# A change to a kernel

A Trainium2 kernel in raw Bass. Each change is traced through the code before it is run; then its result is given, and at the end why.

## The inputs

From the reference program:

~~~python
kernel_name = 'mk_audio_tower_d1_tok_audfeat512_r4_4b8731'
~~~

The reference program's inputs, by name, type and shape:

~~~text
x: float32 [32, 375, 128]
L0_tok_W: float32 [128, 128]
L0_tok_b: float32 [128]
L0_attn_Wu: float32 [384, 128]
L0_attn_bu: float32 [384]
L0_attn_Wv: float32 [384, 128]
L0_attn_bv: float32 [384]
L0_attn_Wo: float32 [128, 384]
L0_attn_bo: float32 [128]
L0_attn_Wp: float32 [128, 1]
L0_attn_bp: float32 [128]
L0_attn_Wl: float32 [3, 128, 128]
L0_attn_bl: float32 [3, 128]
L0_attn_Wr: float32 [384, 128]
L0_attn_br: float32 [384]
L0_ffn_Wg: float32 [128, 8]
L0_ffn_bg: float32 [8]
L0_ffn_W1: float32 [8, 128, 512]
L0_ffn_b1: float32 [8, 512]
L0_ffn_W2: float32 [8, 512, 128]
L0_ffn_b2: float32 [8, 128]
~~~

## The kernel

This version passes the check below. Parts that the changes do not touch are left out, as marked.

~~~python
from contextlib import ExitStack
import concourse.bass as bass
from concourse import mybir
F32 = mybir.dt.float32
F32R = mybir.dt.float32r
I32 = mybir.dt.int32
U32 = mybir.dt.uint32
ALU = mybir.AluOpType
ACT = mybir.ActivationFunctionType
P = 128
B, L, D = 32, 375, 128
K = 128
LO = L - K + 1
HALF = LO // 2
NB = 2
TOK = NB * LO
T = B // NB
PAIRS = T // 2
CH = 384
MC = CH // P
NE, FF = 8, 512
FC = FF // P
GROUPS = TOK // HALF
LN_EPS = 1e-5
SKEW = LO + HALF
LAGS = 512
Q = 64
QG = 4
GR = CH // QG
IT, GI = NE, GR // NE
M_TOK, M_L0, M_R, M_UVG, M_O, M_END = 0, 128, 512, 896, 1672, 2056
UVG = 2 * CH + NE
# ... lines 33 to 39 stand in the diff
    comb_dram = nc.dram_tensor("comb_dram", [2, NE * GROUPS, HALF], F32).ap()
    with ExitStack() as ctx:
        def sem(name):
            return ctx.enter_context(nc.semaphore(name))
        def in_sbuf(stack):
            return lambda name, shape, dt=F32: stack.enter_context(nc.sbuf_tensor(name, shape, dt))
        bank = [ctx.enter_context(nc.psum_tensor(f"bank{i}", [P, 512], F32)) for i in range(8)]
        sb = in_sbuf(ctx)
        mat_sb = sb("mat_sb", [P, M_END])
        col_sb = sb("col_sb", [P, C_END])
        row_sb = sb("row_sb", [1, UVG])
        centre = sb("centre", [P, P])
        mean_mat = sb("mean_mat", [P, P])
        ident = sb("ident", [P, P])
        row_mean = sb("row_mean", [1, P])
        eps_col = sb("eps_col", [P, 1])
        iota_e = sb("iota_e", [P, GROUPS, NE])
        uvg_hi = sb("uvg_hi", [P, UVG], F32R)
        uvg_lo = sb("uvg_lo", [P, UVG], F32R)
        lag_stack = ExitStack()
        lb = in_sbuf(lag_stack)
        idx_i = lb("idx_i", [P, LAGS], I32)
# ... lines 62 to 68 stand in the diff
        featT = lb("featT", [P, B])
        coef = lb("coef", [P, 3, B])
# ... lines 71 to 76 stand in the diff
        early = ExitStack()
        eb = in_sbuf(early)
        V = eb("V", [HALF, 2, CH, B])
        first = ExitStack()
        fb = in_sbuf(first)
# ... lines 82 to 103 stand in the diff
        skew = [hb(f"skew{r}", [P, QG, Q + Q + SKEW]) for r in range(TR)]
        ot = [hb(f"ot{q}", [P, 4, LO]) for q in range(3)]
        vst = [hb(f"vst{q}", [HALF, 2, 16, B]) for q in range(3)]
        w1_raw = hb("w1_raw", [P, FF])
        b1_raw = hb("b1_raw", [1, FF])
        third.close()
        early.close()
        w2_hi = sb("w2_hi", [P, NE, FF], F32R)
        w2_lo = sb("w2_lo", [P, NE, FF], F32R)
        uu = [sb(f"uu{s}", [P, MC, TOK]) for s in range(2)]
        oo = [sb(f"oo{s}", [P, MC, TOK]) for s in range(2)]
# ... lines 115 to 123 left out
        lg = sb("lg", [HALF, GROUPS, NE])
        top = sb("top", [HALF, GROUPS, 8])
        topi = sb("topi", [HALF, GROUPS, 8], U32)
        topf = sb("topf", [HALF, GROUPS, 8])
        turn = sb("turn", [P, 1])
        gap = sb("gap", [HALF, GROUPS])
        ed = sb("ed", [HALF, GROUPS])
        es = sb("es", [HALF, GROUPS])
        pr = sb("pr", [HALF, 2, GROUPS])
        oh = sb("oh", [HALF, 2, GROUPS, NE])
        comb = sb("comb", [HALF, NE, GROUPS])
        cT = sb("cT", [NE * GROUPS, HALF])
        cb = [sb(f"cb{s}", [P, NE, TOK]) for s in range(2)]
        staging = ExitStack()
        w2_raw = [in_sbuf(staging)(f"w2_raw{k}", [P, FF]) for k in range(2)]
        staging.close()
# ... lines 140 to 142 left out
        scaled = [sb(f"scaled{r}", [P, TOK]) for r in range(2)]
        acc = [sb(f"acc{s}", [P, TOK]) for s in range(2)]
        mats_in, cols_in, feat_in = sem("mats_in"), sem("cols_in"), sem("feat_in")
        consts = sem("consts")
        iota_done = sem("iota_done")
# ... lines 148 to 153 stand in the diff
        conv_steps, conv_done = sem("conv_steps"), sem("conv_done")
        h_done, xc_done, sq_done, var_done = sem("h_done"), sem("xc_done"), sem("sq_done"), sem("var_done")
        ln_done, y0_done, ys_done = sem("ln_done"), sem("y0_done"), sem("ys_done")
# ... lines 157 to 163 stand in the diff
        v_staged = sem("v_staged")
        toep_mm, toep_out, skew_ready = sem("toep_mm"), sem("toep_out"), sem("skew_ready")
        o_stored = [sem(f"o_stored{q}") for q in range(3)]
        w1_in, w1_mm, w1_hi_done, w1_lo_done = (sem(n) for n in ("w1_in", "w1_mm", "w1_hi_done", "w1_lo_done"))
        w2_in = [sem(f"w2_in{k}") for k in range(2)]
        w2_hi_done, w2_lo_done = sem("w2_hi_done"), sem("w2_lo_done")
        uoh_in = [sem(f"uoh_in{s}") for s in range(2)]
        y_done, att_done, h2_done = sem("y_done"), sem("att_done"), sem("h2_done")
        xc2, sq2_done, var2, ln2, y0s, yss = (sem(n) for n in ("xc2", "sq2_done", "var2", "ln2", "y0s", "yss"))
        nt2_done, w2s, xn2_done, hi2, lo2 = (sem(n) for n in ("nt2_done", "w2s", "xn2_done", "hi2", "lo2"))
        gate_mm, gate_steps, gap_exp, comb_done, combT, cT_done = (
            sem(n) for n in ("gate_mm", "gate_steps", "gap_exp", "comb_done", "combT", "cT_done"))
        comb_stored = [sem(f"comb_stored{s}") for s in range(2)]
        cb_in = [sem(f"cb_in{s}") for s in range(2)]
# ... lines 178 to 184 stand in the diff
            return col_sb[:, c:c + 1]
        block = ctx.enter_context(nc.Block())
# ... lines 187 to 193 stand in the diff
            sp.dma_start(mat_sb[:], mats).then_inc(mats_in, 16)
            sp.dma_start(col_sb[:], cols).then_inc(cols_in, 16)
            sp.dma_start(row_sb[:], rows).then_inc(cols_in, 16)
# ... lines 197 to 236 stand in the diff
                dst = skew[r][0:Q, :, Q:Q + width] if r % 2 == 0 else skew[r][Q:P, :, 0:width]
                src = bass.AP(lag_dram.tensor, lag_dram.offset + QG * g * LAGS, [[1, Q], [LAGS, QG], [1, width]])
                sp.dma_start(dst, src).then_inc(skew_in[r], 16)
            def load_w1(e):
                sp.dma_start(w1_raw[:], w1[:, bass.ds(e, 1)].rearrange("p a n -> p (a n)")).then_inc(w1_in, 16)
                sp.dma_start(b1_raw[:], b1[bass.ds(e, 1), :]).then_inc(w1_in, 16)
# ... lines 243 to 249 stand in the diff
            def toeplitz(i, more):
                for q in range(3):
                    for r in range(TR):
                        if more or q < 2:
                            g = GI * i + 4 * q + r
                            sp.wait_ge(toep_mm, g + 1)
                            load_skew(g + TR, r)
                    sp.wait_ge(toep_out, EV_CR + GI * i + 4 * q + 4)
                    sp.dma_start(o_groups[bass.ds(3 * i + q, 1)].rearrange("a p q l -> (a p) q l"), ot[q][:]
                                 ).then_inc(o_stored[q], 16)
                if more:
                    sp.wait_ge(w1_mm, i + 1)
                    load_w1(i + 1)
            with sp.Fori(0, IT - 1) as i:
# ... lines 264 to 267 left out
            for q in range(3):
                sp.wait_ge(o_stored[q], DMA_CR + 16 * IT)
            def load_uoh(t, s):
                sp.dma_start(uu[s][:], u_dram[bass.ds(t, 1)].rearrange("a p m n -> (a p) m n")).then_inc(uoh_in[s], 16)
                for c in range(MC):
                    sp.dma_start(oo[s][:, c].rearrange("p (b l) -> p b l", b=NB),
                                 o_dram[P * c:P * c + P, bass.ds(NB * t, NB), :]).then_inc(uoh_in[s], 16)
                sp.dma_start(hh[s][:], h_dram[bass.ds(t, 1)].rearrange("a p n -> (a p) n")).then_inc(uoh_in[s], 16)
# ... lines 276 to 289 left out
            def tiles(i, prep_last, load):
                for s in range(2):
# ... lines 292 to 299 left out
                    sp.dma_start(out[:, bass.ds(t, 1), :].rearrange("p a n -> p (a n)"), acc[s][:]
                                 ).then_inc(out_stored[s], 16)
            tiles(0, True, True)
            with sp.Fori(1, PAIRS - 1) as i:
                tiles(i, True, True)
            tiles(PAIRS - 1, False, False)
            for s in range(2):
# ... lines 307 to 312 stand in the diff
            pool.memset(ident[:], 0.0).then_inc(consts, 1)
            pool.wait_ge(consts, 4)
            pool.affine_select(out=centre[:], in_=centre[:], compare_op=ALU.not_equal, fill=1.0 - 1.0 / D,
                               base=0, pattern=[[-1, P]], channel_multiplier=1).then_inc(consts, 1)
            pool.affine_select(out=ident[:], in_=ident[:], compare_op=ALU.not_equal, fill=1.0,
# ... lines 318 to 323 stand in the diff
                    if not first:
                        pool.wait_ge(toep_mm, GI * i + 4 * q + 4 - GI)
                    pool.tensor_copy(vst[q][:], V[:, :, bass.ds(48 * i + 16 * q, 16), :]).then_inc(v_staged, 1)
            stage_v(0, True)
            with pool.Fori(1, IT) as i:
                stage_v(i, False)
            def gated(t, s, i):
                pool.wait_ge(uoh_in[s], 80 * (i + 1))
                pool.tensor_tensor(uu[s][:], uu[s][:], oo[s][:], ALU.mult).then_inc(y_done, 1)
            def experts(t, s, i, more, first):
                for e in range(NE):
# ... lines 335 to 342 left out
                    pool.tensor_tensor(acc[s][:], src[:], scaled[e % 2][:], ALU.add).then_inc(added, 1)
                    if e == 4 and more:
# ... lines 345 to 349 left out
            with pool.Fori(1, PAIRS - 1) as i:
                for s in range(2):
                    experts(2 * i + s, s, i, True, False)
            for s in range(2):
                experts(T - 2 + s, s, PAIRS - 1, False, False)
        @block.tensor
        def _(pe):
            def split_product(ps, w_hi_, w_lo_, a_hi, a_lo, start, stop):
# ... lines 358 to 421 stand in the diff
                        pe.wait_ge(w1_in, 32 * i + 32)
                        pe.wait_ge(w1_lo_done, i + W_CR)
                        pe.matmul(bank[4][:], centre[:], w1_raw[:], start=True, stop=False)
                        pe.matmul(bank[4][:], row_mean[:], b1_raw[:], start=False, stop=True).then_inc(w1_mm, 1)
                    pe.wait_ge(skew_ready, GI * i + r + 1)
# ... lines 427 to 429 left out
                    ps = bank[r % 4]
                    for k in range(2):
                        for c in range(QG):
                            mm = pe.matmul(ps[32 * c:32 * c + 32, 0:LO],
                                           vst[r // 4][:, k, QG * (r % 4) + c, :],
                                           skew[r % TR][0:HALF, c, Q + HALF * k:Q + HALF * k + LO],
                                           start=k == 0, stop=k == 1, skip_group_check=True)
                    mm.then_inc(toep_mm, 1)
            with pe.Fori(0, IT) as i:
                toeplitz(i)
            pe.wait_ge(toep_out, EV_CR + GR)
            pe.wait_ge(w1_lo_done, W_CR + NE)
            UP, DOWN, ATT, XC = bank[0:4], bank[4:6], bank[6], bank[7]
# ... lines 443 to 449 left out
            def prep_xc(t, s):
# ... lines 451 to 453 left out
                pe.matmul(XC[:, 0:TOK], centre[:], h2[s][:], start=True, stop=True).then_inc(xc2, 1)
            def prep_var(t):
                pe.wait_ge(sq2_done, t + 1)
                pe.matmul(ATT[:, 0:TOK], mean_mat[:], sq2[:], start=True, stop=True).then_inc(var2, 1)
            def prep_gate(t, s):
# ... lines 459 to 461 left out
                for q in range(GROUPS):
                    th = hl3[s][:, 0, HALF * q:HALF * q + HALF]
                    tl = hl3[s][:, 1, HALF * q:HALF * q + HALF]
                    ps = ATT[0:HALF, NE * q:NE * q + NE]
# ... lines 466 to 469 left out
            def prep_turn(t):
                pe.wait_ge(comb_done, t + 1)
                pe.transpose(ATT[0:NE * GROUPS, 64:64 + HALF], comb[:].rearrange("p e g -> p (e g)"),
                             ident[0:HALF, 0:HALF]).then_inc(combT, 1)
# ... lines 474 to 516 left out
            with pe.Fori(1, PAIRS - 1) as i:
                for s in range(2):
                    tile(2 * i + s, s)
            tile(T - 2, 0)
            tile(T - 1, 1, prep=False)
            for k in range(NE * FC - LAG, NE * FC):
# ... lines 523 to 594 stand in the diff
                        act.wait_ge(o_stored[r // 4], 16 * i + DMA_CR)
                    act.wait_ge(toep_mm, GI * i + r + 1)
                    act.activation(ot[r // 4][:, r % 4, ::-1], bank[r % 4][:, 0:LO], ACT.Copy).then_inc(toep_out, 1)
                    if r == GI // 2:
                        act.wait_ge(w1_mm, i + 1)
                        act.activation(w1_hi[:, bass.ds(i, 1)].rearrange("p a n -> p (a n)"), bank[4][:], ACT.Copy
                                       ).then_inc(w1_hi_done, 1)
            with act.Fori(0, IT) as i:
                toeplitz(i)
            for e in range(NE):
                act.wait_ge(w2_in[e % 2], 16 * (e // 2) + 16)
                act.activation(w2_hi[:, e], w2_raw[e % 2][:], ACT.Copy).then_inc(w2_hi_done, 1)
            ATT, XC = bank[6], bank[7]
            def prep_sq(t):
                act.wait_ge(xc2, t + 1)
                act.activation(sq2[:], XC[:, 0:TOK], ACT.Square).then_inc(sq2_done, 1)
            def prep_rstd(t):
                act.wait_ge(var2, t + 1)
                act.activation(lnv2[:], ATT[:, 0:TOK], ACT.Ln, bias=eps_col[:]).then_inc(ln2, 1)
                act.wait_ge(ln2, t + 1)
                if not (isinstance(t, int) and t < 1):
                    act.wait_ge(xn2_done, t)
                act.activation(y02[:], lnv2[:], ACT.Exp, scale=-0.5).then_inc(y0s, 1)
                act.wait_ge(y0s, t + 1)
                act.activation(ys2[:], y02[:], ACT.Square).then_inc(yss, 1)
            def prep_hi(t, s):
                act.wait_ge(xn2_done, t + 1)
                if not (isinstance(t, int) and t < 2):
                    act.wait_ge(up_mm, NE * FC * (t - 1))
                act.activation(hl3[s][:, 0], xn2[:], ACT.Copy, bias=1.0).then_inc(hi2, 1)
# ... lines 625 to 627 left out
            def tile(t, s, prep):
                for k in range(NE * FC):
# ... lines 630 to 635 left out
                            prep_hi(t + 1, 1 - s)
                        if k == 23:
                            prep_exp(t + 1)
                    j = NE * FC * t + k
                    act.wait_ge(up_mm, j + 1)
# ... lines 641 to 646 stand in the diff
            prep_exp(0)
            tile(0, 0, True)
            tile(1, 1, True)
            with act.Fori(1, PAIRS - 1) as i:
                for s in range(2):
                    tile(2 * i + s, s, True)
            tile(T - 2, 0, True)
            tile(T - 1, 1, False)
        @block.vector
        def _(dve):
            dve.sem_inc(xn_done, XN_CR)
            dve.sem_inc(w1_lo_done, W_CR)
            dve.memset(eps_col[:], LN_EPS)
            dve.wait_ge(cols_in, 32)
            dve.tensor_scalar(tok_bias[:], col(C_TOKB), 0.1, -3.0, ALU.mult, ALU.add).then_inc(coef_steps, 1)
            dve.wait_ge(iota_done, 2)
            dve.tensor_copy(idx_f[:], idx_i[:]).then_inc(iota_done, 1)
# ... lines 664 to 670 left out
            dve.wait_ge(tau_done, 1)
            tau = coef[:, 0]
            step(dve.tensor_tensor(pw[:, 1], tau, tau, ALU.mult))
            step(dve.tensor_scalar(den[:, 0], tau, 1.0, None, ALU.add))
            for j in range(1, 7):
                step(dve.scalar_tensor_tensor(den[:, j], pw[:, j], 1.0, den[:, j - 1], ALU.add, ALU.mult))
                step(dve.tensor_tensor(pw[:, j + 1], pw[:, j], pw[:, j], ALU.mult))
            step(dve.tensor_scalar(coef[:, 1], pw[:, 7], -1.0, None, ALU.mult))
            step(dve.reciprocal(coef[:, 2], den[:, 6]))
# ... lines 680 to 693 stand in the diff
                    t = 2 * i + s
                    dve.wait_ge(x_in[s], 16 * i + 16)
                    dve.wait_ge(h_done, 2 * t + 2)
                    dve.tensor_copy(tn[s][:], coef[:, :, bass.ds(NB * t, NB)]).then_inc(conv_steps, 1)
                    for b in range(NB):
                        if b == 0:
                            dve.wait_ge(conv_steps, 5 * t + 1)
                        dve.scalar_tensor_tensor(ee[s][:, b], xt[s][:, b, 0:LO - 1], tn[s][:, 1, b:b + 1],
                                                 xt[s][:, b, K:L], ALU.mult, ALU.add).then_inc(conv_steps, 1)
                        dve.tensor_tensor_scan(sc[s][:, b, 0:K], tn[s][:, 0, b:b + 1].to_broadcast([P, K]),
                                               xt[s][:, b, 0:K], 0.0, ALU.mult, ALU.add).then_inc(conv_steps, 1)
                    for b in range(NB):
                        dve.wait_ge(conv_steps, 5 * t + 3 + 2 * b)
# ... lines 707 to 734 stand in the diff
                    dve.wait_ge(skew_in[r % TR], 16 * (3 * i + r // TR) + 16)
                    if r % 2 == 0:
                        ins = dve.tensor_copy(b[Q:P, :, Q:Q + SKEW], b[0:Q, :, 2 * Q:2 * Q + SKEW])
                    else:
                        ins = dve.tensor_copy(b[0:Q, :, Q:Q + SKEW], b[Q:P, :, 0:SKEW])
                    ins.then_inc(skew_ready, 1)
                    if r == GI // 2 + 2:
                        dve.wait_ge(w1_hi_done, i + 1)
                        w = bass.ds(i, 1)
                        dve.tensor_tensor(w1_lo[:, w].rearrange("p a n -> p (a n)"), bank[4][:],
                                          w1_hi[:, w].rearrange("p a n -> p (a n)").bitcast(F32), ALU.subtract
                                          ).then_inc(w1_lo_done, 1)
            with dve.Fori(0, IT) as i:
# ... lines 748 to 752 left out
            ATT, XC = bank[6], bank[7]
# ... lines 754 to 760 left out
            def prep_nt(t):
                dve.wait_ge(yss, t + 1)
                dve.scalar_tensor_tensor(nt2[:], ATT[:, 0:TOK], LN_EPS, ys2[:], ALU.add, ALU.mult).then_inc(nt2_done, 1)
            def prep_w(t):
                dve.wait_ge(nt2_done, t + 1)
                dve.scalar_tensor_tensor(nt2[:], nt2[:], -3.0, y02[:], ALU.add, ALU.mult).then_inc(w2s, 1)
            def prep_xn(t):
# ... lines 768 to 770 left out
                dve.scalar_tensor_tensor(xn2[:], XC[:, 0:TOK], -0.5, nt2[:], ALU.mult, ALU.mult).then_inc(xn2_done, 1)
# ... lines 772 to 776 left out
            route_steps, top_steps = sem("route_steps"), sem("top_steps")
# ... lines 778 to 785 left out
            def prep_index(t):
                dve.wait_ge(top_steps, 8 * t + GROUPS)
# ... lines 788 to 791 left out
            def prep_comb(t):
# ... lines 793 to 798 left out
                dve.tensor_scalar(es[:], ed[:], 1.0, None, ALU.add).then_inc(route_steps, 1)
# ... lines 800 to 802 left out
                dve.tensor_tensor(pr[:, 1], ed[:], pr[:, 0], ALU.mult).then_inc(route_steps, 1)
                for j in range(2):
                    dve.tensor_tensor(oh[:, j], iota_e[0:HALF], bc(topf[:, :, j]), ALU.is_equal).then_inc(route_steps, 1)
                dve.wait_ge(route_steps, S * t + 6)
                for j in range(2):
                    dve.tensor_tensor(oh[:, j], oh[:, j], bc(pr[:, j]), ALU.mult).then_inc(route_steps, 1)
# ... lines 809 to 811 left out
                dve.tensor_tensor(comb[:].rearrange("p e g -> p g e"), oh[:, 0], oh[:, 1], ALU.add).then_inc(comb_done, 1)
            def prep_turn(t):
                dve.wait_ge(combT, t + 1)
                dve.tensor_copy(cT[:], ATT[0:NE * GROUPS, 64:64 + HALF]).then_inc(cT_done, 1)
            def scale(t, e, s, i):
# ... lines 817 to 820 left out
                dve.scalar_tensor_tensor(scaled[e % 2][:], bank[4 + e % 2][:, 0:TOK], col(C_B2 + e), cb[s][:, e],
                                         ALU.add, ALU.mult).then_inc(scaled_done, 1)
# ... lines 823 to 909 left out
~~~

## The check

Each version is built for the chip and then run in the instruction-level simulator with its race detector on. The run must end, and the outputs must be finite and agree with the reference within bounds. A version can fail by a data race, a semaphore race, a deadlock, NaN or inf, wrong values, a read of memory that it has not written, or a refusal by the build. The simulator fills memory that was never written with NaN and refuses most reads of bytes that still belong to an earlier tile. The race detector takes semaphore waits and drains, with what follows from them, as order. Queue order serves between TensorE's matmuls and transposes, except in the row-tile case below; on another engine it does not order a compute instruction's write after an earlier compute instruction's read, whatever the distance. It also counts as data races, when nothing orders them, two engines on one PSUM bank and 32-partition quadrant, reads included; two matmuls from different row tiles of one tiling mode into one bank and quadrant; and two Pool instructions in which different Q7 cores both read or both write the same 16 partitions, the cores being counted from each operand's start partition. A wait on an engine's compute instruction covers its earlier compute instructions. Most reads of SBUF or PSUM bytes last written under another tensor's name are refused, padding included.

## Change 1, to the kernel above

~~~diff
--- before.py
+++ after.py
@@ -33,7 +33,6 @@
 C_TOKB, C_WP, C_BP, C_BL, C_BR, C_BO, C_B2, C_END = 0, 1, 2, 3, 6, 9, 10, 18
 def build(nc, x, feat, mats, cols, rows, b1, w1, w2, out):
     h_dram = nc.dram_tensor("h_dram", [T, P, TOK], F32).ap()
-    xn_dram = nc.dram_tensor("xn_dram", [T, P, 2, TOK], F32).ap()
     u_dram = nc.dram_tensor("u_dram", [T, P, MC, TOK], F32).ap()
     lag_dram = nc.dram_tensor("lag_dram", [CH, LAGS], F32).ap()
     o_dram = nc.dram_tensor("o_dram", [CH, B, LO], F32).ap()
@@ -62,7 +61,10 @@
         idx_f = lb("idx_f", [P, LAGS])
         r_h = lb("r_h", [P, LAGS])
         r_sq = lb("r_sq", [P, LAGS])
+        r_ms = lb("r_ms", [P, LAGS])
         r_rms = lb("r_rms", [P, LAGS])
+        w_layer = lb("w_layer", [P, P])
+        b_layer = lb("b_layer", [P, 1])
         r_inv = lb("r_inv", [P, LAGS])
         r_g = lb("r_g", [P, LAGS])
         lag_sb = lb("lag_sb", [P, MC, LAGS])
@@ -71,6 +73,7 @@
         pw = lb("pw", [P, 8, B])
         den = lb("den", [P, 7, B])
         tok_bias = lb("tok_bias", [P, 1])
+        ee = [lb(f"ee{s}", [P, NB, LO - 1]) for s in range(2)]
         lag_stack.close()
         w1_hi = sb("w1_hi", [P, NE, FF], F32R)
         w1_lo = sb("w1_lo", [P, NE, FF], F32R)
@@ -82,22 +85,15 @@
         iota_i = fb("iota_i", [P, GROUPS, NE], I32)
         xt = [fb(f"xt{s}", [P, NB, L]) for s in range(2)]
         tn = [fb(f"tn{s}", [P, 3, NB]) for s in range(2)]
-        ee = [fb(f"ee{s}", [P, NB, LO - 1]) for s in range(2)]
         sc = [fb(f"sc{s}", [P, NB, L]) for s in range(2)]
         ht = [fb(f"ht{s}", [P, TOK]) for s in range(2)]
         sq1 = [fb(f"sq1{s}", [P, TOK]) for s in range(2)]
         lnv1 = [fb(f"lnv1{s}", [P, TOK]) for s in range(2)]
         y01 = [fb(f"y01{s}", [P, TOK]) for s in range(2)]
-        ys1 = [fb(f"ys1{s}", [P, TOK]) for s in range(2)]
-        nt1 = [fb(f"nt1{s}", [P, TOK]) for s in range(2)]
         xn1 = [fb(f"xn1{s}", [P, TOK]) for s in range(2)]
-        hl1 = [fb(f"hl1{s}", [P, 2, TOK], F32R) for s in range(2)]
+        hl1 = [[fb(f"hl1{par}{s}", [P, 2, TOK], F32R) for s in range(2)] for par in range(2)]
+        ut = [fb(f"ut{s}", [P, MC, TOK]) for s in range(2)]
         first.close()
-        second = ExitStack()
-        gb = in_sbuf(second)
-        hl2 = [gb(f"hl2{s}", [P, 2, TOK], F32R) for s in range(2)]
-        ut = [gb(f"ut{s}", [P, MC, TOK]) for s in range(2)]
-        second.close()
         third = ExitStack()
         hb = in_sbuf(third)
         TR = 4
@@ -148,6 +144,7 @@
         z_done, tau_done, coef_steps = sem("z_done"), sem("tau_done"), sem("coef_steps")
         fold_mm, fold_hi, fold_lo = sem("fold_mm"), sem("fold_hi"), sem("fold_lo")
         lag_h, lag_sq, lag_ms, lag_rms = sem("lag_h"), sem("lag_sq"), sem("lag_ms"), sem("lag_rms")
+        lag_copied, lag_staged, lag_r = sem("lag_copied"), sem("lag_staged"), sem("lag_r")
         lag_add, lag_inv, lag_g, lag_mm = sem("lag_add"), sem("lag_inv"), sem("lag_g"), sem("lag_mm")
         lag_out, lag_stored = sem("lag_out"), sem("lag_stored")
         x_in = [sem(f"x_in{s}") for s in range(2)]
@@ -157,7 +154,6 @@
         nt_done, w_done, xn_done = sem("nt_done"), sem("w_done"), sem("xn_done")
         hi_done, lo_done = sem("hi_done"), sem("lo_done")
         stored1 = [sem(f"stored1{s}") for s in range(2)]
-        xn_in = [sem(f"xn_in{s}") for s in range(2)]
         uv_mm, uv_act = sem("uv_mm"), sem("uv_act")
         u_stored = [sem(f"u_stored{s}") for s in range(2)]
         skew_in = [sem(f"skew_in{r}") for r in range(TR)]
@@ -178,7 +174,7 @@
         up_mm, hid_h, hid_l, down_mm = sem("up_mm"), sem("hid_h"), sem("hid_l"), sem("down_mm")
         scaled_done, added = sem("scaled_done"), sem("added")
         out_stored = [sem(f"out_stored{s}") for s in range(2)]
-        H_CR, XN_CR, UV_CR, EV_CR, W_CR, ST_CR, DMA_CR = 4, 2, 7, 4, 1, 32, 16
+        H_CR, XN_CR, XC_CR, UV_CR, UM_CR, EV_CR, W_CR, DMA_CR = 4, 2, 2, 4, 14, 4, 1, 16
         def m(a, n):
             return mat_sb[:, a:a + n]
         def col(c):
@@ -187,7 +183,7 @@
         @block.sync
         def _(sp):
             for s in range(2):
-                sp.sem_inc(stored1[s], ST_CR)
+                sp.sem_inc(stored1[s], DMA_CR)
                 sp.sem_inc(u_stored[s], DMA_CR)
             for q in range(3):
                 sp.sem_inc(o_stored[q], DMA_CR)
@@ -197,40 +193,20 @@
             sp.dma_start(featT[:], feat).then_inc(feat_in, 16)
             for s in range(2):
                 sp.dma_start(xt[s][:], x[:, NB * s:NB * s + NB, :]).then_inc(x_in[s], 16)
+            def store_h(g):
+                for s in range(2):
+                    t = 2 * g + s
+                    sp.wait_ge(h_done, H_CR + 2 * t + 2)
+                    sp.dma_start(h_dram[bass.ds(t, 1)].rearrange("a p n -> (a p) n"), ht[s][:]).then_inc(stored1[s], 16)
+            with sp.Fori(0, PAIRS - 1) as g:
+                for s in range(2):
+                    t = 2 * g + s
+                    sp.wait_ge(conv_done, 2 * t + 2)
+                    sp.dma_start(xt[s][:], x[:, bass.ds(NB * (t + 2), NB), :]).then_inc(x_in[s], 16)
+                store_h(g)
+            store_h(PAIRS - 1)
             sp.wait_ge(lag_out, MC)
             sp.dma_start(lag_dram.rearrange("(m p) n -> p m n", p=P), lag_sb[:]).then_inc(lag_stored, 16)
-            def tokens(i, more):
-                for s in range(2):
-                    t = 2 * i + s
-                    if more:
-                        sp.wait_ge(conv_done, 2 * t + 2)
-                        sp.dma_start(xt[s][:], x[:, bass.ds(NB * (t + 2), NB), :]).then_inc(x_in[s], 16)
-                for s in range(2):
-                    t = 2 * i + s
-                    sp.wait_ge(h_done, H_CR + 2 * t + 2)
-                    sp.dma_start(h_dram[bass.ds(t, 1)].rearrange("a p n -> (a p) n"), ht[s][:]).then_inc(stored1[s], 16)
-                    sp.wait_ge(hi_done, t + 1)
-                    sp.wait_ge(lo_done, t + 1)
-                    sp.dma_start(xn_dram[bass.ds(t, 1)].rearrange("a p k n -> (a p) k n"), hl1[s][:].bitcast(F32)).then_inc(stored1[s], 16)
-            with sp.Fori(0, PAIRS - 1) as i:
-                tokens(i, True)
-            tokens(PAIRS - 1, False)
-            for s in range(2):
-                sp.wait_ge(stored1[s], ST_CR + 32 * PAIRS)
-            for s in range(2):
-                sp.dma_start(hl2[s][:].bitcast(F32), xn_dram[s]).then_inc(xn_in[s], 16)
-            def project(i, more):
-                for s in range(2):
-                    t = 2 * i + s
-                    sp.wait_ge(uv_act, UV_CR + 7 * t + 3)
-                    sp.dma_start(u_dram[bass.ds(t, 1)].rearrange("a p m n -> (a p) m n"), ut[s][:]).then_inc(u_stored[s], 16)
-                    if more:
-                        sp.wait_ge(uv_mm, 7 * t + 7)
-                        sp.dma_start(hl2[s][:].bitcast(F32), xn_dram[bass.ds(t + 2, 1)].rearrange("a p k n -> (a p) k n")
-                                     ).then_inc(xn_in[s], 16)
-            with sp.Fori(0, PAIRS - 1) as i:
-                project(i, True)
-            project(PAIRS - 1, False)
             sp.wait_ge(lag_stored, 16)
             def load_skew(g, r):
                 width = SKEW + Q
@@ -243,7 +219,8 @@
             o_groups = o_dram.rearrange("(n q c) b l -> n (c b) q l", q=4, c=QG)
             for s in range(2):
                 sp.wait_ge(u_stored[s], DMA_CR + 16 * PAIRS)
-            sp.wait_ge(uv_mm, 7 * T)
+                sp.wait_ge(stored1[s], DMA_CR + 16 * PAIRS)
+            sp.wait_ge(uv_mm, UM_CR + 7 * T)
             for r in range(TR):
                 load_skew(r, r)
             load_w1(0)
@@ -307,6 +284,7 @@
                 sp.wait_ge(out_stored[s], 16 * PAIRS)
         @block.gpsimd
         def _(pool):
+            pool.sem_inc(h_done, H_CR)
             pool.memset(mean_mat[:], 1.0 / D).then_inc(consts, 1)
             pool.memset(row_mean[:], 1.0 / D).then_inc(consts, 1)
             pool.memset(centre[:], -1.0 / D).then_inc(consts, 1)
@@ -318,6 +296,41 @@
                                base=0, pattern=[[-1, P]], channel_multiplier=1).then_inc(consts, 1)
             pool.iota(idx_i[:], pattern=[[-1, LAGS]], base=LO - 1, channel_multiplier=0).then_inc(iota_done, 1)
             pool.iota(iota_i[:], pattern=[[0, GROUPS], [1, NE]], base=0, channel_multiplier=0).then_inc(iota_done, 1)
+            def scale_h(g):
+                for s in range(2):
+                    t = 2 * g + s
+                    pool.wait_ge(conv_done, 2 * t + 2)
+                    pool.wait_ge(stored1[s], 16 * g + DMA_CR)
+                    pool.wait_ge(xc_done, t + 1)
+                    for b in range(NB):
+                        pool.tensor_scalar(ht[s][:, LO * b:LO * b + LO], sc[s][:, b, K - 1:L], tn[s][:, 2, b:b + 1],
+                                           None, ALU.mult).then_inc(h_done, 1)
+            def stage_layer(l):
+                pool.wait_ge(lag_h, l + 1)
+                pool.tensor_copy(w_layer[:], mat_sb[:, bass.ds(P * l + M_L0, P)]).then_inc(lag_staged, 1)
+                pool.tensor_copy(b_layer[:], col_sb[:, bass.ds(l + C_BL, 1)]).then_inc(lag_staged, 1)
+            def pair(g, par, ahead=True):
+                for s in range(2):
+                    t = 2 * g + s
+                    pool.wait_ge(y0_done, t + 1)
+                    pool.tensor_tensor(sq1[s][:], y01[s][:], y01[s][:], ALU.mult).then_inc(ys_done, 1)
+                if ahead:
+                    scale_h(g + 1)
+                for s in range(2):
+                    t = 2 * g + s
+                    pool.wait_ge(xn_done, XN_CR + t + 1)
+                    if not isinstance(g, int) or g > 0:
+                        pool.wait_ge(uv_mm, 14 * g)
+                    pool.tensor_scalar(hl1[par][s][:, 0], xn1[s][:], 1.0, None, ALU.add).then_inc(hi_done, 1)
+            pool.wait_ge(mats_in, 16)
+            pool.wait_ge(cols_in, 32)
+            scale_h(0)
+            pair(0, 0)
+            with pool.Fori(0, 3) as j:
+                stage_layer(j)
+                pair(2 * j + 1, 1)
+                pair(2 * j + 2, 0)
+            pair(PAIRS - 1, 1, False)
             pool.wait_ge(uv_act, UV_CR + 7 * T)
             def stage_v(i, first):
                 for q in range(3):
@@ -358,64 +371,91 @@
                 pe.matmul(ps, w_hi_, a_hi, start=start, stop=False)
                 pe.matmul(ps, w_hi_, a_lo, start=False, stop=False)
                 return pe.matmul(ps, w_lo_, a_hi, start=False, stop=stop)
+            pe.sem_inc(xc_done, XC_CR)
+            pe.sem_inc(uv_mm, UM_CR)
+            XC1, VAR1, UV = bank[0:2], bank[2:4], bank[4:8]
+            NET = VAR1[1]
             pe.wait_ge(mats_in, 16)
             pe.wait_ge(feat_in, 16)
-            pe.matmul(bank[0][:, 0:B], m(M_TOK, P), featT[:], start=True, stop=True).then_inc(z_done, 1)
+            pe.matmul(UV[2][:, 0:B], m(M_TOK, P), featT[:], start=True, stop=True).then_inc(z_done, 1)
             pe.wait_ge(consts, 6)
             pe.wait_ge(cols_in, 32)
             HU = UVG // 2
             for k in range(2):
-                pe.matmul(bank[1 + k][:, 0:HU], centre[:], m(M_UVG + k * HU, HU), start=True, stop=False)
-                pe.matmul(bank[1 + k][:, 0:HU], row_mean[:], row_sb[:, k * HU:(k + 1) * HU],
+                pe.matmul(UV[k][:, 0:HU], centre[:], m(M_UVG + k * HU, HU), start=True, stop=False)
+                pe.matmul(UV[k][:, 0:HU], row_mean[:], row_sb[:, k * HU:(k + 1) * HU],
                           start=False, stop=True).then_inc(fold_mm, 1)
-            for layer in range(4):
-                pe.wait_ge(lag_sq, layer + 1)
-                pe.matmul(bank[3][:, 0:LAGS], mean_mat[:], r_sq[:], start=True, stop=True).then_inc(lag_ms, 1)
-                pe.wait_ge(lag_g, layer + 1)
-                if layer < 3:
-                    pe.matmul(bank[4][:, 0:LAGS], m(M_L0 + P * layer, P), r_g[:], start=True, stop=True
-                              ).then_inc(lag_mm, 1)
-                else:
-                    for c in range(MC):
-                        pe.matmul(bank[5 + c][:, 0:LAGS], m(M_R + P * c, P), r_g[:], start=True, stop=True
-                                  ).then_inc(lag_mm, 1)
-            def norm1(i):
-                for s in range(2):
-                    t = 2 * i + s
+            def net_ms(l):
+                pe.wait_ge(lag_sq, l + 1)
+                pe.matmul(NET[:, 0:LAGS], mean_mat[:], r_sq[:], start=True, stop=True).then_inc(lag_ms, 1)
+            def net_layer(l, g):
+                pe.wait_ge(lag_g, l + 1)
+                pe.wait_ge(lag_staged, 2 * l + 2)
+                pe.wait_ge(nt_done, 2 * g + 2)
+                pe.matmul(NET[:, 0:LAGS], w_layer[:], r_g[:], start=True, stop=True).then_inc(lag_mm, 1)
+            def net_last():
+                pe.wait_ge(lag_g, 4)
+                pe.wait_ge(xn_done, XN_CR + T)
+                for c in range(MC):
+                    pe.matmul(bank[c][:, 0:LAGS], m(M_R + P * c, P), r_g[:], start=True, stop=True).then_inc(lag_r, 1)
+            def centred(g):
+                for s in range(2):
+                    t = 2 * g + s
                     pe.wait_ge(h_done, H_CR + 2 * t + 2)
                     pe.wait_ge(xn_done, t + 1)
-                    pe.matmul(bank[s][:, 0:TOK], centre[:], ht[s][:], start=True, stop=True).then_inc(xc_done, 1)
-                for s in range(2):
-                    t = 2 * i + s
+                    pe.matmul(XC1[s][:, 0:TOK], centre[:], ht[s][:], start=True, stop=True).then_inc(xc_done, 1)
+            def variance(g, copied):
+                for s in range(2):
+                    t = 2 * g + s
                     pe.wait_ge(sq_done, t + 1)
-                    pe.matmul(bank[2 + s][:, 0:TOK], mean_mat[:], sq1[s][:], start=True, stop=True
+                    if s == 1 and copied is not None:
+                        pe.wait_ge(lag_copied, copied)
+                    pe.matmul(VAR1[s][:, 0:TOK], mean_mat[:], sq1[s][:], start=True, stop=True
                               ).then_inc(var_done, 1)
+            def project(g, par, ahead=True, net=None, last=False):
+                for k in range(14):
+                    if ahead and k == 8:
+                        centred(g + 2)
+                    if ahead and k == 12:
+                        variance(g + 2, None if net is None else net + 2)
+                    if net is not None and k == 3:
+                        net_layer(net, g + 1)
+                    if net is not None and k == 7:
+                        net_ms(net + 1)
+                    if last and k == 2:
+                        net_last()
+                    s, c = k // 7, k % 7
+                    t = 2 * g + s
+                    hi, lo = hl1[par][s][:, 0], hl1[par][s][:, 1]
+                    if c == 0:
+                        pe.wait_ge(hi_done, t + 1)
+                        pe.wait_ge(lo_done, t + 1)
+                    pe.wait_ge(uv_act, 7 * t + c + 1)
+                    ps = UV[(14 * par + k) % 4]
+                    if c < MC:
+                        split_product(ps[:, 0:TOK], uvg_hi[:, P * c:P * c + P], uvg_lo[:, P * c:P * c + P],
+                                      hi, lo, True, True).then_inc(uv_mm, 1)
+                    else:
+                        q = c - MC
+                        th, tl = hi[:, HALF * q:HALF * q + HALF], lo[:, HALF * q:HALF * q + HALF]
+                        pe.matmul(ps[0:HALF, 0:CH], th, uvg_hi[:, CH:2 * CH], start=True, stop=False)
+                        pe.matmul(ps[0:HALF, 0:CH], th, uvg_lo[:, CH:2 * CH], start=False, stop=False)
+                        pe.matmul(ps[0:HALF, 0:CH], tl, uvg_hi[:, CH:2 * CH], start=False, stop=True
+                                  ).then_inc(uv_mm, 1)
+            net_ms(0)
+            centred(0)
+            variance(0, 1)
+            centred(1)
+            variance(1, None)
             pe.wait_ge(tau_done, 1)
             pe.wait_ge(fold_lo, 2)
-            pe.wait_ge(lag_rms, 4)
-            with pe.Fori(0, PAIRS) as i:
-                norm1(i)
-            pe.wait_ge(xn_done, XN_CR + T)
+            with pe.Fori(0, 3) as j:
+                project(2 * j, 0)
+                project(2 * j + 1, 1, net=j)
+            project(PAIRS - 2, 0, ahead=False)
+            project(PAIRS - 1, 1, ahead=False, last=True)
+            pe.wait_ge(uv_act, UV_CR + 7 * T)
             pe.wait_ge(lag_out, MC)
-            def project(i):
-                for s in range(2):
-                    t = 2 * i + s
-                    pe.wait_ge(xn_in[s], 16 * i + 16)
-                    hi, lo = hl2[s][:, 0], hl2[s][:, 1]
-                    for c in range(MC):
-                        pe.wait_ge(uv_act, 7 * t + c + 1)
-                        split_product(bank[c][:, 0:TOK], uvg_hi[:, P * c:P * c + P], uvg_lo[:, P * c:P * c + P],
-                                      hi, lo, True, True).then_inc(uv_mm, 1)
-                    for q in range(GROUPS):
-                        pe.wait_ge(uv_act, 7 * t + 4 + q)
-                        ps = bank[3 + q][0:HALF, 0:CH]
-                        th, tl = hi[:, HALF * q:HALF * q + HALF], lo[:, HALF * q:HALF * q + HALF]
-                        pe.matmul(ps, th, uvg_hi[:, CH:2 * CH], start=True, stop=False)
-                        pe.matmul(ps, th, uvg_lo[:, CH:2 * CH], start=False, stop=False)
-                        pe.matmul(ps, tl, uvg_hi[:, CH:2 * CH], start=False, stop=True).then_inc(uv_mm, 1)
-            with pe.Fori(0, PAIRS) as i:
-                project(i)
-            pe.wait_ge(uv_act, UV_CR + 7 * T)
             def toeplitz(i):
                 for r in range(GI):
                     if r == GI // 2:
@@ -523,72 +563,80 @@
                 down(T - 1, k)
         @block.scalar
         def _(act):
-            act.sem_inc(h_done, H_CR)
             act.sem_inc(uv_act, UV_CR)
             act.sem_inc(toep_out, EV_CR)
             act.wait_ge(cols_in, 32)
             act.wait_ge(z_done, 1)
             act.wait_ge(coef_steps, 1)
-            act.activation(coef[:, 0], bank[0][:, 0:B], ACT.Sigmoid, bias=tok_bias[:], scale=0.1).then_inc(tau_done, 1)
+            UV, NET = bank[4:8], bank[3]
+            act.activation(coef[:, 0], UV[2][:, 0:B], ACT.Sigmoid, bias=tok_bias[:], scale=0.1).then_inc(tau_done, 1)
             HU = UVG // 2
+            act.wait_ge(iota_done, 3)
+            act.activation(r_h[:], idx_f[:], ACT.Identity, bias=col(C_BP), scale=col(C_WP)).then_inc(lag_h, 1)
+            act.wait_ge(lag_h, 1)
+            act.activation(r_sq[:], r_h[:], ACT.Square).then_inc(lag_sq, 1)
             for k in range(2):
                 act.wait_ge(fold_mm, k + 1)
-                act.activation(uvg_hi[:, k * HU:(k + 1) * HU], bank[1 + k][:, 0:HU], ACT.Copy).then_inc(fold_hi, 1)
-            act.wait_ge(iota_done, 3)
-            act.activation(r_h[:], idx_f[:], ACT.Identity, bias=col(C_BP), scale=col(C_WP)).then_inc(lag_h, 1)
-            for layer in range(4):
-                act.wait_ge(lag_h, layer + 1)
-                act.activation(r_sq[:], r_h[:], ACT.Square).then_inc(lag_sq, 1)
-                act.wait_ge(lag_ms, layer + 1)
-                act.activation(r_rms[:], bank[3][:, 0:LAGS], ACT.Sqrt).then_inc(lag_rms, 1)
-                if layer < 3:
-                    act.wait_ge(lag_mm, layer + 1)
-                    act.activation(r_h[:], bank[4][:, 0:LAGS], ACT.Identity, bias=col(C_BL + layer)).then_inc(lag_h, 1)
-                else:
-                    for c in range(MC):
-                        act.wait_ge(lag_mm, 4 + c)
-                        act.activation(lag_sb[:, c], bank[5 + c][:, 0:LAGS], ACT.Identity, bias=col(C_BR + c)
-                                       ).then_inc(lag_out, 1)
-            def norm1(i):
-                for s in range(2):
-                    t = 2 * i + s
-                    act.wait_ge(conv_done, 2 * t + 2)
-                    act.wait_ge(stored1[s], 32 * i + ST_CR)
-                    for b in range(NB):
-                        act.activation(ht[s][:, LO * b:LO * b + LO], sc[s][:, b, K - 1:L], ACT.Copy,
-                                       scale=tn[s][:, 2, b:b + 1]).then_inc(h_done, 1)
-                for s in range(2):
-                    t = 2 * i + s
-                    act.wait_ge(xc_done, t + 1)
-                    act.activation(sq1[s][:], bank[s][:, 0:TOK], ACT.Square).then_inc(sq_done, 1)
-                for s in range(2):
-                    t = 2 * i + s
+                act.activation(uvg_hi[:, k * HU:(k + 1) * HU], UV[k][:, 0:HU], ACT.Copy).then_inc(fold_hi, 1)
+            def square(g, s):
+                t = 2 * g + s
+                act.wait_ge(xc_done, XC_CR + t + 1)
+                act.activation(sq1[s][:], bank[s][:, 0:TOK], ACT.Square).then_inc(sq_done, 1)
+            def rstd(g, rms=None):
+                act.preload_act_table_set("natural_log_exp_and_others")
+                for s in range(2):
+                    t = 2 * g + s
                     act.wait_ge(var_done, t + 1)
                     act.wait_ge(xn_done, t + 1)
                     act.activation(lnv1[s][:], bank[2 + s][:, 0:TOK], ACT.Ln, bias=eps_col[:]).then_inc(ln_done, 1)
                     act.wait_ge(ln_done, t + 1)
                     act.activation(y01[s][:], lnv1[s][:], ACT.Exp, scale=-0.5).then_inc(y0_done, 1)
-                    act.wait_ge(y0_done, t + 1)
-                    act.activation(ys1[s][:], y01[s][:], ACT.Square).then_inc(ys_done, 1)
-                for s in range(2):
-                    t = 2 * i + s
-                    act.wait_ge(xn_done, XN_CR + t + 1)
-                    act.activation(hl1[s][:, 0], xn1[s][:], ACT.Copy, bias=1.0).then_inc(hi_done, 1)
-            with act.Fori(0, PAIRS) as i:
-                norm1(i)
-            def project(i):
-                for s in range(2):
-                    t = 2 * i + s
-                    act.wait_ge(u_stored[s], 16 * i + DMA_CR)
-                    for c in range(MC):
-                        act.wait_ge(uv_mm, 7 * t + c + 1)
-                        act.activation(ut[s][:, c], bank[c][:, 0:TOK], ACT.Silu).then_inc(uv_act, 1)
-                    for q in range(GROUPS):
-                        act.wait_ge(uv_mm, 7 * t + 4 + q)
+                if rms is not None:
+                    act.wait_ge(lag_copied, rms + 1)
+                    act.activation(r_rms[:], r_ms[:], ACT.Sqrt).then_inc(lag_rms, 1)
+            def project(g, par, ahead=True, net=None, last=False):
+                for k in range(14):
+                    if ahead and k in (9, 10):
+                        square(g + 2, k - 9)
+                    if net is not None and k == 4:
+                        act.wait_ge(lag_mm, net + 1)
+                        act.activation(r_h[:], NET[:, 0:LAGS], ACT.Identity, bias=b_layer[:]).then_inc(lag_h, 1)
+                        act.wait_ge(lag_h, net + 2)
+                        act.activation(r_sq[:], r_h[:], ACT.Square).then_inc(lag_sq, 1)
+                    if last and k == 4:
+                        for c in range(MC):
+                            act.wait_ge(lag_r, c + 1)
+                            act.activation(lag_sb[:, c], bank[c][:, 0:LAGS], ACT.Identity, bias=col(C_BR + c)
+                                           ).then_inc(lag_out, 1)
+                    s, c = k // 7, k % 7
+                    t = 2 * g + s
+                    ps = UV[(14 * par + k) % 4]
+                    if c == 0:
+                        act.wait_ge(u_stored[s], 16 * g + DMA_CR)
+                    act.wait_ge(uv_mm, UM_CR + 7 * t + c + 1)
+                    if c < MC:
+                        act.activation(ut[s][:, c], ps[:, 0:TOK], ACT.Silu).then_inc(uv_act, 1)
+                    else:
+                        q = c - MC
                         act.activation(V[:, q % 2, :, bass.ds(NB * t + q // 2, 1)].rearrange("p c a -> p (c a)"),
-                                       bank[3 + q][0:HALF, 0:CH], ACT.Silu).then_inc(uv_act, 1)
-            with act.Fori(0, PAIRS) as i:
-                project(i)
+                                       ps[0:HALF, 0:CH], ACT.Silu).then_inc(uv_act, 1)
+                    if c == MC:
+                        act.wait_ge(uv_act, UV_CR + 7 * t + MC)
+                        act.dma_start(u_dram[bass.ds(t, 1)].rearrange("a p m n -> (a p) m n"), ut[s][:]
+                                      ).then_inc(u_stored[s], 16)
+            for s in range(2):
+                square(0, s)
+            rstd(0)
+            for s in range(2):
+                square(1, s)
+            with act.Fori(0, 3) as j:
+                rstd(2 * j + 1, j)
+                project(2 * j, 0)
+                rstd(2 * j + 2)
+                project(2 * j + 1, 1, net=j)
+            rstd(PAIRS - 1, 3)
+            project(PAIRS - 2, 0, ahead=False)
+            project(PAIRS - 1, 1, ahead=False, last=True)
             def toeplitz(i):
                 for r in range(GI):
                     if r % 4 == 0:
@@ -641,6 +689,7 @@
                     if not (isinstance(t, int) and t == 0 and k < NR):
                         act.wait_ge(down_mm, j - NR + 1)
                     act.activation(hid_hi[k % NR][:], bank[k % 4][:, 0:TOK], ACT.Relu).then_inc(hid_h, 1)
+            act.preload_act_table_set("natural_log_exp_and_others")
             prep_sq(0)
             prep_rstd(0)
             prep_hi(0, 0)
@@ -680,14 +729,17 @@
             HU = UVG // 2
             for k in range(2):
                 dve.wait_ge(fold_hi, k + 1)
-                dve.tensor_tensor(uvg_lo[:, k * HU:(k + 1) * HU], bank[1 + k][:, 0:HU],
+                dve.tensor_tensor(uvg_lo[:, k * HU:(k + 1) * HU], bank[4 + k][:, 0:HU],
                                   uvg_hi[:, k * HU:(k + 1) * HU].bitcast(F32), ALU.subtract).then_inc(fold_lo, 1)
-            for layer in range(4):
-                dve.wait_ge(lag_rms, layer + 1)
+            def net_copy(l):
+                dve.wait_ge(lag_ms, l + 1)
+                dve.tensor_copy(r_ms[:], bank[3][:, 0:LAGS]).then_inc(lag_copied, 1)
+            def net_norm(l):
+                dve.wait_ge(lag_rms, l + 1)
                 dve.tensor_scalar(r_rms[:], r_rms[:], 1e-8, None, ALU.add).then_inc(lag_add, 1)
-                dve.wait_ge(lag_add, layer + 1)
+                dve.wait_ge(lag_add, l + 1)
                 dve.reciprocal(r_inv[:], r_rms[:]).then_inc(lag_inv, 1)
-                dve.wait_ge(lag_inv, layer + 1)
+                dve.wait_ge(lag_inv, l + 1)
                 dve.scalar_tensor_tensor(r_g[:], r_h[:], 0.0, r_inv[:], ALU.max, ALU.mult).then_inc(lag_g, 1)
             def conv(i):
                 for s in range(2):
@@ -707,28 +759,38 @@
                         dve.tensor_tensor_scan(sc[s][:, b, K:L], tn[s][:, 0, b:b + 1].to_broadcast([P, LO - 1]),
                                                ee[s][:, b], sc[s][:, b, K - 1:K], ALU.mult, ALU.add
                                                ).then_inc(conv_done, 1)
-            def norm1(i):
-                for s in range(2):
-                    t = 2 * i + s
+            def norm1(g, par):
+                for s in range(2):
+                    t = 2 * g + s
                     dve.wait_ge(ys_done, t + 1)
-                    dve.scalar_tensor_tensor(nt1[s][:], bank[2 + s][:, 0:TOK], LN_EPS, ys1[s][:], ALU.add, ALU.mult
+                    dve.scalar_tensor_tensor(sq1[s][:], bank[2 + s][:, 0:TOK], LN_EPS, sq1[s][:], ALU.add, ALU.mult
                                              ).then_inc(nt_done, 1)
+                for s in range(2):
+                    t = 2 * g + s
                     dve.wait_ge(nt_done, t + 1)
-                    dve.scalar_tensor_tensor(lnv1[s][:], nt1[s][:], -3.0, y01[s][:], ALU.add, ALU.mult
+                    dve.scalar_tensor_tensor(lnv1[s][:], sq1[s][:], -3.0, y01[s][:], ALU.add, ALU.mult
                                              ).then_inc(w_done, 1)
                     dve.wait_ge(w_done, t + 1)
                     dve.scalar_tensor_tensor(xn1[s][:], bank[s][:, 0:TOK], -0.5, lnv1[s][:], ALU.mult, ALU.mult
                                              ).then_inc(xn_done, 1)
                 for s in range(2):
-                    t = 2 * i + s
+                    t = 2 * g + s
                     dve.wait_ge(hi_done, t + 1)
-                    dve.scalar_tensor_tensor(hl1[s][:, 1], xn1[s][:], 1.0, hl1[s][:, 0].bitcast(F32),
+                    dve.scalar_tensor_tensor(hl1[par][s][:, 1], xn1[s][:], 1.0, hl1[par][s][:, 0].bitcast(F32),
                                              ALU.add, ALU.subtract).then_inc(lo_done, 1)
             conv(0)
-            with dve.Fori(1, PAIRS) as i:
-                conv(i)
-                norm1(i - 1)
-            norm1(PAIRS - 1)
+            net_copy(0)
+            conv(1)
+            norm1(0, 0)
+            with dve.Fori(0, 3) as j:
+                conv(2 * j + 2)
+                norm1(2 * j + 1, 1)
+                net_norm(j)
+                conv(2 * j + 3)
+                norm1(2 * j + 2, 0)
+                net_copy(j + 1)
+            norm1(PAIRS - 1, 1)
+            net_norm(3)
             def toeplitz(i):
                 for r in range(GI):
                     b = skew[r % TR]
~~~

### Trace

1. The diff, hunk by hunk.
 - `xn_dram` is dropped.
 - `r_ms`, `w_layer`, `b_layer` and `ee` join the lag region under `w1_hi`/`w1_lo`.
 - `first` loses `ee`, `ys1` and `nt1`. It gains four `hl1` (two parities) and `ut`. The `second` region goes.
 - New semaphores are `lag_copied`, `lag_staged` and `lag_r`; `xn_in` goes. Credits are now H 4, XN 2, XC 2, UV 4, UM 14, EV 4, W 1, DMA 16.
 - SP: loads of x, stores of h, no xn round trip, no u stores. It waits on `u_stored`, `stored1` and `uv_mm`.
 - Pool: `ht` scaling, y squared into `sq1`, the hi part of `hl1`, layer staging, then `stage_v`.
 - PE: banks 0-1 XC, 2-3 VAR (bank 3 also NET), 4-7 UV in rotation.
 - ACT: evictions, Ln/Exp, and the `u_dram` store by `act.dma_start`.
 - DVE: in-place `sq1`, net pieces between the pairs.

2. Sizes. LO=248, HALF=124, TOK=496, T=16, PAIRS=8. Lag region: eight 2048-byte tensors (16384), `w_layer` 512, `b_layer` 32, `lag_sb` 6144, `featT` 128, `coef` 384, `pw` 1024, `den` 896, `tok_bias` 32, `ee` about 3968. The sum is 29504, below the 32768 of `w1_hi` plus `w1_lo` (taken as the same shape), so V is clear of it.

3. Space, with 32-byte rounding. Base: 8224+96+3104+2048+32+128+6208 = 19840. Plus 32768 is 52608, and V (98304) ends at 150912. `first`: 128 + xt 6016 + tn 64 + sc 6016 + five pairs of 3968 (19840) + hl1 15872 + ut 11904 = 59840, so it ends at 210752. The Trainium skill gives about 208 KiB usable, 212992 bytes. It fits by about 2,000.

4. UV banks. PE waits `uv_act >= 7*t+c+1`, with n=7t+c. With UV_CR=4 this means n-3 evictions are done, through index n-4, the previous user of bank n%4. `(14*par+k)%4` equals (14g+k)%4 because 14g mod 4 is 0 or 2 with the parity. Trip n=0 passes on the credit; the earlier contents of UV[0..2] are released by `tau_done` and `fold_lo, 2`. These banks are safe.

5. Bank 3 shared by NET and VAR. `net_ms(0)` writes it, then `variance(0, 1)` waits `lag_copied, 1` at s=1. In `project(2j+1, 1, net=j)`, `net_layer` waits `nt_done, 2*g+2` with g=2j+2, so DVE's variance read is over. ACT reads at k=4; `net_ms` waits `lag_sq`; the next variance waits `lag_copied, j+2`. For j=0 that is 2, given by `net_copy(1)` after `norm1(2, 0)`, whose inputs precede it. No cycle shows here.

6. `hl1` reuse. Pool waits `uv_mm >= 14*g`, credit 14, so projections through pair g-2 have finished, which were the last readers of that parity. For g=1 the wait is trivially met and parity 1 is fresh. The lo write follows `hi_done`. Closed.

7. `ht`, `sc`, `tn`. `scale_h` waits `conv_done 2t+2`, `stored1[s] 16g+16` (stores through g-1) and `xc_done t+1` with credit 2 (matmul t-2 done). DVE's conv waits `h_done 2t+2` with credit 4, so scaling of t-2 is done. Order holds both ways.

8. `sq1` in place. Pool squares after `y0_done`, which follows `var_done`. DVE waits `ys_done`. ACT's next square waits on `xc_done`, whose matmul waited `xn_done` for t-2. Question: does DVE overwrite `xn1` before its own lo read ends? The `nt_done` wait inside `norm1` is on a later DVE instruction and covers the earlier read.

9. Deadlock. `centred(g+2)` at k=8 of pair g needs `h_done` of g+2, from Pool's `pair(g+1)`, which needs y0 of g+1. ACT issues `rstd(2j+1)` before `project(2j)` and `rstd(2j+2)` before `project(2j+1)`. DVE issues `conv(2j+2)` before `norm1(2j+1)`. Layer staging waits `lag_h, j+1`, produced one trip earlier. The chain advances.

10. Removed block: SP issued the u stores, and `ut` lived in `second`. Old `second` held hl2 (7936 bytes), then ut at offsets 7936-19840 from 150912. New offsets in `first`: iota_i to 128, xt to 6144, tn to 6208, sc to 12224, ht 16192, sq1 20160, lnv1 24128, y01 28096, xn1 32064, hl1 47936, ut[0] 47936-53888, ut[1] 53888-59840.

11. What lies there in `third`, which starts at the same 150912? skew: 4 tensors of 4*500*4 = 8000 give 32000. ot: 3*3968 ends at 43904. vst: 4096 each, so vst[0] 43904-48000, vst[1] 48000-52096, vst[2] 52096-56192. Thus vst[0] touches the last 32 bytes of hl1 `hl11`'s end region plus 64 bytes of ut[0]; vst[1] lies inside ut[0]; vst[2] covers parts of ut[0] and ut[1]. Partitions 0-123 are common.

12. Correction to step 11: vst[0] shares 4032 bytes with the last `hl1` tensor and 64 bytes with ut[0]. The other ranges stand.

13. Who orders the vst writes after the readers of ut? Pool has `pool.wait_ge(uv_act, UV_CR + 7 * T)`, then `stage_v(0, True)`. With `first` true the `toep_mm` wait is skipped, so `pool.tensor_copy(vst[q][:], ...)` follows directly. The reader is `act.dma_start(u_dram..., ut[s][:]).then_inc(u_stored[s], 16)`, issued after the third Silu of each tile. `uv_act` counts ACT's activations only. The skill's DMA page says the order to rely on is the completion semaphore; issuing the DMA or finishing later activations does not mean its reads have ended.

14. Does an indirect path carry `u_stored`? ACT's last waits are `u_stored[s] >= 16*7+16 = 128`, with credit 16: seven stores, through t=12 and t=13. The stores of t=14 and t=15 are awaited only by SP, `sp.wait_ge(u_stored[s], DMA_CR + 16 * PAIRS)`, before `load_skew`. Pool's first three copies do not wait on anything downstream of that SP wait. So the t=14 read of ut[0] is unordered with vst[0], vst[1] and vst[2], and the t=15 read of ut[1] with vst[2].

15. Other aliases. SP's skew and w1 loads follow its `u_stored`, `stored1` and `uv_mm` waits. ACT's `ot` writes follow `toep_mm`. The `hl1` reads under vst[0] ended before the last `uv_act`. These close.

16. Forecast: build and startup should go through, since space holds and no cycle was found. The first fault is the Pool write of vst over ut while the last u stores may still be reading, unordered in every schedule. The detector should report it as a data race at the start of `stage_v(0, True)`.

Verdict before the run: it fails with a data race (chance of passing: 4 in 100).

### Result

The version failed with a data race.

~~~text
RaceCondition: Single-core race (core 0)
WRITE(vst0) without proper synchronization with prior op READ(ut0) that updates u_stored0 to 144, but this WRITE only waited on u_stored0 >= 128. The prior op is SDMA packets on HWDGE queue of Activation (qActDynamicHW) engines 0,1,2,3,4,5,6,7,8,9,10,11,12,13,14,15 (#14 on engine 0).
Prior Instruction I-3922 : ACT DMACopy wait:S[uv_act]>=105 out=[dt.float32@u_dram_set+2666496:[[1488, 128], [1, 1488]]] in=[dt.float32@ut0_set:[[1488, 128], [1, 1488]]] queue=qActDynamicHW mode=Copy oob_is_err=True cce_op=AluOpType.bypass single_packet=False ant_dge_precooked=True  update:S[u_stored0]+=16
Current Instruction I-697 :  PL TensorCopy wait:S[uv_act]>=116 out=[dt.float32@vst0_set:[[1024, 124], [1, 1024]]] in=[dt.float32@V_set:[[24576, 124], [12288, 2], [1, 512]]]  update:S[v_staged]++1
~~~

## Trying a fix

Steps 13 and 14 found this fault: the READ is ACT's `ut[0]` store of t=14, bringing `u_stored0` to 144; I-697, first copy of `stage_v(0, True)`, inherits only 128 from ACT. Pool must await both stores' completion; SP's wait comes too late in another queue.

~~~diff
--- before.py
+++ after.py
@@ -333,4 +333,6 @@
             pair(PAIRS - 1, 1, False)
             pool.wait_ge(uv_act, UV_CR + 7 * T)
+            for s in range(2):
+                pool.wait_ge(u_stored[s], DMA_CR + 16 * PAIRS)
             def stage_v(i, first):
                 for q in range(3):
~~~

Each `u_stored` ends at 16 + 16 * 8 = 144, so the two waits cover every store out of `ut` before the first `vst` write. ACT issues those stores without needing `stage_v`, so no cycle arises, and no later increment disturbs the counts. The copies of the loop inherit the order. What remains is a second fault hidden behind this one, perhaps in the left-out lines; the traced aliases and bank uses give no sign of one. Chance of passing: 90 in 100.

The patched version passed the check.

The run confirms that two waits for 144 on Pool close the race; the patched version was not run on a chip. They cure the fault. `vst[0]` and `vst[1]` miss `ut[1]`, so their copies do not need the wait for its last store; by the offsets that wait could stand before the copy into `vst[2]`. No run tested either wait alone. SP's wait is not itself "too late": Pool's first copies simply depend on nothing behind it.

## Why change 1 failed

The deciding rule is in the Trainium skill's DMA page: only the full completion count shows that a DMA has finished, so a count of activations proves at most that a store which ACT has not itself waited for was issued.

In the first kernel `ut` stood at offsets 7936-19840, under `skew`, and SP waited for `u_stored` before `load_skew`. A chip is exposed too, since a late read could send V data to `u_dram`; not run.

The trace in hindsight. The forecast was right, and steps 13 and 14 decided it.

Step 11 is false in "touches the last 32 bytes of hl1 `hl11`'s end region": `vst[0]` overlaps 47936-43904 = 4032 bytes of `hl1`. Step 12 is false in "shares 4032 bytes with the last `hl1` tensor": that tensor, `hl111`, has 3968 bytes, and the other 64 belong to `hl110`. The 64 bytes of `ut[0]` are right.

The message does not name the pairs of `ut` with `vst[1]` and `vst[2]`; the same two waits in the patched version cover them. Its pass bears out step 3's finding that the space fits and shows no second fault behind the race.

To carry over. When a tensor that a DMA reads or writes is moved to other aliased bytes, list the later owners of those bytes and check that the first write of each is ordered after the DMA's full completion count, by its own wait or through a chain of waits. A compute semaphore of the engine that issued the DMA does not by itself give that order.
